# A change to a kernel

A Trainium2 kernel in raw Bass. Each change is traced through the code before it is run; then its result is given, and at the end why.

## The inputs

The reference program's inputs, by name, type and shape:

~~~text
L0_attn_x: float32 [8, 1024, 256]
L0_attn_Wq: float32 [16, 256, 16]
L0_attn_Wk: float32 [16, 256, 16]
L0_attn_Wv: float32 [16, 256, 16]
L0_ffn_Wg: float32 [256, 1024]
L0_ffn_bg: float32 [1024]
L0_ffn_Wu: float32 [256, 1024]
L0_ffn_bu: float32 [1024]
L0_ffn_Wd: float32 [1024, 256]
L0_ffn_bd: float32 [256]
L0_ffn_Wq: float32 [256, 512]
L0_ffn_keys: float32 [4, 64, 2, 64]
L0_ffn_down_embed: float32 [1024, 256]
L0_ffn_up_embed: float32 [1024, 256]
L1_attn_wq: float32 [128, 256]
L1_attn_wk: float32 [128, 256]
L1_attn_wv: float32 [128, 256]
L1_attn_wo: float32 [256, 128]
L1_ffn_Wm: float32 [256, 256]
L1_ffn_bm: float32 [256]
L1_ffn_expert_emb: float32 [32, 16]
L1_ffn_W1: float32 [16, 32, 128]
L1_ffn_b1: float32 [16, 128]
L1_ffn_W2: float32 [16, 128, 32]
L1_ffn_b2: float32 [16, 32]
L1_ffn_Wo: float32 [256, 256]
L1_ffn_bo: float32 [256]
~~~

## The kernel

This version passes the check below. Parts that the changes do not touch are left out, as marked.

~~~python
from contextlib import ExitStack
import numpy as np
import concourse.bass as bass
from concourse import mybir
F32 = mybir.dt.float32
BF16 = mybir.dt.bfloat16
F32R = mybir.dt.float32r
ALU = mybir.AluOpType
ACT = mybir.ActivationFunctionType
AX = mybir.AxisListType
P = 128
D = 256
DC = D // P
T = 1024
KT = T // P
BANK = 512
EPS = 1e-5
FAR = -1e30
def wait(engine, sem, value):
    if not isinstance(value, int) or value > 0:
        engine.wait_ge(sem, value)
def load_x(nc, x, X, STATS, B, loads, consts):
    with ExitStack() as ctx:
        loaded = [ctx.enter_context(nc.semaphore(f"x_loaded{b}")) for b in range(B)]
        with nc.Block() as block:
            @block.sync
            def _(sp):
                for b in range(B):
                    sp.dma_start(X[:, KT * b:KT * (b + 1), :],
                                 x[b].rearrange("(t p) d -> p t d", p=P)).then_inc(loaded[b], 16)
                loads(sp)
            @block.gpsimd
            def _(pool):
                consts(pool)
            @block.vector
            def _(dve):
                for b in range(B):
                    dve.wait_ge(loaded[b], 16)
                    for t in range(KT):
                        tile_stats(nc, X, STATS, KT * b + t)
def tile_stats(nc, X, STATS, t):
    nc.vector.bn_stats(STATS[:, t, :], X[:, t, :])
def ln_scales(nc, STATS, MEAN, RS, tag, loads=None, consts=None):
    with ExitStack() as ctx:
# ... lines 45 to 47 left out
        with nc.Block() as block:
            if loads is not None:
                @block.sync
                def _(sp):
                    loads(sp)
            if consts is not None:
                @block.gpsimd
                def _(pool):
                    consts(pool)
            @block.vector
            def _(dve):
# ... lines 59 to 61 left out
                dve.drain()
                nc.vector.tensor_scalar(MEAN[:, :], MEAN[:, :], 0.5, None, ALU.mult)
                nc.vector.tensor_tensor(DM, DM, DM, ALU.mult)
                nc.vector.tensor_scalar(VE, VE, 1.0 / D, EPS, ALU.mult, ALU.add)
                dve.drain()
                nc.vector.scalar_tensor_tensor(out=VE, in0=DM, scalar=0.25, in1=VE,
                                               op0=ALU.mult, op1=ALU.add).then_inc(var_ready, 1)
                dve.wait_ge(sd_ready, 1)
                dve.wait_ge(var_ready, 1)
                nc.vector.reciprocal(R0, SD)
                dve.drain()
                nc.vector.tensor_tensor(R1, R0, R0, ALU.mult)
                dve.drain()
                nc.vector.tensor_tensor(R1, R1, VE, ALU.mult)
                dve.drain()
                nc.vector.tensor_scalar(R1, R1, -0.5, 1.5, ALU.mult, ALU.add)
                dve.drain()
                nc.vector.tensor_tensor(RS[:, :], R0, R1, ALU.mult)
            @block.scalar
            def _(act):
                act.wait_ge(var_ready, 1)
                nc.scalar.activation(SD, VE, ACT.Sqrt).then_inc(sd_ready, 1)
def causal_attention(nc, x, X, STATS, MEAN, RS, B, Wq, Wk, Wv, ident, identb):
# ... lines 85 to 133 stand in the diff
        def sem(name):
            return ctx.enter_context(nc.semaphore(name))
        wq = sb("wq_sb", [P, DC, H, HS])
        wk = sb("wk_sb", [P, DC, H, HS])
        wv = sb("wv_sb", [P, DC, H, HS])
        maskq = sb("mask_query_major", [P, P], BF16)
# ... lines 140 to 172 stand in the diff
        rowmax_ready = sem("rowmax_ready")
        scores_ready = sem("scores_ready")
        probs_ready = sem("probs_ready")
# ... lines 176 to 189 stand in the diff
                    sp.dma_start(dst[:, c, :, :], w[:, c * P:(c + 1) * P, :].rearrange("h p d -> p h d"))\
                      .then_inc(weights_in, 16)
        def consts(pool):
            nc.gpsimd.memset(maskq[:, :], 0.0).then_inc(masks_zeroed, 1)
# ... lines 194 to 482 stand in the diff
    with ExitStack() as ctx:
        PS = [ctx.enter_context(nc.psum_tensor(f"prep{i}", [P, BANK], F32)) for i in range(2)]
        filled = ctx.enter_context(nc.semaphore("prep_filled"))
        copied = ctx.enter_context(nc.semaphore("prep_copied"))
        zeroed = ctx.enter_context(nc.semaphore("prep_zeroed"))
        PAIRS = [(p, r) for p in range(2) for r in range(H // 2)]
        with nc.Block() as block:
            @block.tensor
            def _(pe):
                pe.wait_ge(loaded, 16 * (DC + 3))
                n = 0
                for s, r in PAIRS:
                    wait(pe, copied, n - 1)
                    for c in range(DC):
                        mm = nc.tensor.transpose(PS[n % 2][:, c * P:(c + 1) * P],
                                                 WQ[:, c, s, 2 * r * KD:2 * (r + 1) * KD], ident[:, :])
                    mm.then_inc(filled, 1)
                    n += 1
                for s, r in PAIRS:
                    wait(pe, copied, n - 1)
                    nc.tensor.transpose(PS[n % 2][:, 0:NK],
                                        KY[:, s, 2 * r:2 * (r + 1), :].rearrange("k h n -> k (h n)"),
                                        ident[0:NK, 0:NK]).then_inc(filled, 1)
                    n += 1
                for c in range(DC):
                    wait(pe, copied, n)
# ... lines 509 to 513 left out
                for b in range(NB):
                    wait(pe, copied, n - 1)
# ... lines 516 to 521 left out
            def _(dve):
                nc.vector.memset(KB[:, :, :, :], 0.0)
                dve.drain()
# ... lines 525 to 543 left out
def expert_ffn(nc, X, STATS, MEAN, RS, B, Wg, bg, Wu, bu, Wd, bd, Wq, keys, down, up, ident):
    H, NK, _, KD = keys.shape
# ... lines 546 to 551 left out
    TM = TT * P
    NM = B * KT // TT
    TOPK = 8
    with ExitStack() as ctx:
        def sb(name, shape, dt=F32):
            return ctx.enter_context(nc.sbuf_tensor(name, shape, dt))
        def sem(name):
            return ctx.enter_context(nc.semaphore(name))
# ... lines 560 to 568 left out
        XN = sb("xn0", [P, TT, D])
        XT = sb("xnT0", [P, DC, TM])
        SM = sb("sims", [P, TT, 2, H, NK])
        A = sb("pair_sums", [P, H, NE])
        E = sb("pair_exp", [P, 2, NE])
        S = sb("expert_weight", [P, TT, NE])
# ... lines 575 to 583 left out
        RZ = sb("recip_z", [P, H])
# ... lines 585 to 593 left out
        def loads(sp):
# ... lines 595 to 600 left out
            for dst, src in moves:
                sp.dma_start(dst, src).then_inc(weights_in, 16)
# ... lines 603 to 614 left out
        F = [ctx.enter_context(nc.psum_tensor(f"front0_{i}", [P, BANK], F32)) for i in range(2)]
# ... lines 616 to 619 left out
        xn_ready = sem("xn0_ready")
        front_done = sem("front0_done")
        front_free = sem("front0_free")
# ... lines 623 to 638 left out
        block = ctx.enter_context(nc.Block())
        EXPS_AT = {5: (2, range(0, 2)), 9: (2, range(2, 4)), 11: (3, range(0, 2)), 13: (3, range(2, 4))}
        @block.tensor
        def _(pe):
            pe.wait_ge(weights_in, ALL_IN)
            def turn_xn(m, t):
                k = 2 * TT * m + t
                pe.wait_ge(xn_ready, TT * m + t + 1)
# ... lines 647 to 703 left out
            def outputs(m, following):
                front = {(turn_weights, 0): [(turn_xn, 0), (turn_xn, 1)], (mlp_out, 0): [(turn_xn, 2), (turn_xn, 3)],
# ... lines 706 to 725 left out
        def _(pool):
            pool.wait_ge(weights_in, ALL_IN)
            with pool.Fori(0, NM) as m:
                pool.wait_ge(xn_ready, TT * (m + 1))
                xs = X[:, bass.ds(TT * m, TT), :]
# ... lines 731 to 740 left out
        def _(act):
# ... lines 742 to 744 left out
            def front(m):
# ... lines 746 to 790 left out
        def _(dve):
# ... lines 792 to 797 left out
            def norm(m):
                for t in range(TT):
                    nc.vector.tensor_scalar(XN[:, t, :], X[:, TT * m + t, :], MEAN[:, bass.ds(TT * m + t, 1)],
                                            RS[:, bass.ds(TT * m + t, 1)], ALU.subtract, ALU.mult)\
                      .then_inc(xn_ready, 1)
# ... lines 803 to 850 left out
            def weigh(m, t):
                tok = slice(t * P, (t + 1) * P)
                dve.wait_ge(st_done, TT * m + t + 1)
                nc.vector.tensor_tensor(SD[:, :, tok], SP[:, :, :], SD[:, :, tok], ALU.mult).then_inc(w_ready, 1)
            def add(m, t):
# ... lines 856 to 906 left out
def rotary_attention(nc, X, STATS, MEAN, RS, B, Wq, Wk, Wv, Wo, cos_d, sin_d, ident):
    HD = Wq.shape[0]
    SCALE = 1.0 / float(np.sqrt(HD))
    UNITS = [("x", t) for t in range(KT)] + [("v", 0), ("r", 0, 0, 0), ("v", 1)] + \
            [("r", side, q, swapped) for side in range(2) for q in range(2) for swapped in range(2)][1:]
    UPB = len(UNITS)
    UNITS_AT = [range(0, 4), range(4, 8), range(8, 9), range(9, 11), range(11, 13), range(13, 14),
                range(14, 16), range(16, 17), range(17, 18), range(0), range(0)]
    with ExitStack() as ctx:
        def sb(name, shape, dt=F32):
            return ctx.enter_context(nc.sbuf_tensor(name, shape, dt))
        def sem(name):
            return ctx.enter_context(nc.semaphore(name))
# ... lines 920 to 924 left out
        XN = sb("xn1", [P, KT, D])
        XT = sb("xnT1", [P, DC, T])
        QR = sb("q_turned", [HD, 2, T])
        KR = sb("k_turned", [HD, 2, T])
        RC = sb("rot_cos_part", [HD, BANK])
        RSN = sb("rot_sin_part", [HD, BANK])
        V = sb("values1", [P, 2, KT, HD])
        PQ = sb("probs", [P, 2, T])
        PT = sb("probsT1", [P, 2, KT, P])
# ... lines 934 to 937 left out
        RZ = sb("recip_sum1", [P, 4])
        F = [ctx.enter_context(nc.psum_tensor(f"front1_{i}", [P, BANK], F32)) for i in range(2)]
# ... lines 940 to 944 left out
        front_done = sem("front1_done")
        front_free = sem("front1_free")
        xn_ready = sem("xn1_ready")
# ... lines 948 to 953 left out
        pv_done = sem("pv1_done")
# ... lines 955 to 965 left out
        block = ctx.enter_context(nc.Block())
# ... lines 967 to 1085 left out
            def norm(b, t):
                nc.vector.tensor_scalar(XN[:, t, :], X[:, KT * b + t, :], MEAN[:, bass.ds(KT * b + t, 1)],
                                        RS[:, bass.ds(KT * b + t, 1)], ALU.subtract, ALU.mult).then_inc(xn_ready, 1)
# ... lines 1089 to 1156 left out
    I = W1.shape[2]
    G = P // HD
# ... lines 1159 to 1162 left out
    NM = B * KT // TT
# ... lines 1164 to 1167 left out
    NG = NU // GE
    with ExitStack() as ctx:
        def sb(name, shape, dt=F32):
            return ctx.enter_context(nc.sbuf_tensor(name, shape, dt))
        def sem(name):
            return ctx.enter_context(nc.semaphore(name))
# ... lines 1174 to 1182 left out
        XN = sb("xn2", [P, TT, D])
        XT = sb("xnT2", [P, DC, TM])
        HX = sb("slices", [P, HC, TM])
        PCH = sb("slice_parts", [P, HC, 2, TM], F32R)
        HS = sb("slice_stack", [P, 2, H, TM], F32R)
# ... lines 1188 to 1194 left out
        RZ = sb("gate_recip", [P, TT, H])
# ... lines 1196 to 1214 left out
        xn_ready = sem("xn2_ready")
# ... lines 1216 to 1244 left out
        block = ctx.enter_context(nc.Block())
        FRONT = [("n", 0), ("n", 1), ("x", 0), ("x", 1), ("x", 2), ("x", 3), ("h", 0), ("s", 0), ("h", 1), ("s", 1),
                 ("l", 0), ("m", 0), ("m", 1), ("d", 0), ("r", 0), ("k", 0), ("w", 0), ("g", 0)]
# ... lines 1248 to 1309 left out
            def turn_x(m, t, k):
                pe.wait_ge(xn_ready, TT * m + t + 1)
                pe.wait_ge(misc_free, k + 1)
                for c in range(DC):
                    mm = nc.tensor.transpose(MB[:, c * P:(c + 1) * P], XN[:, t, c * P:(c + 1) * P], ident[:, :])
                mm.then_inc(misc_done, 1)
# ... lines 1316 to 1444 left out
            def norm(m, half, _):
                for t in range(2 * half, 2 * half + 2):
                    nc.vector.tensor_scalar(XN[:, t, :], X[:, TT * m + t, :], MEAN[:, TT * m + t:TT * m + t + 1],
                                            RS[:, TT * m + t:TT * m + t + 1], ALU.subtract, ALU.mult).then_inc(xn_ready, 1)
            def turn_x(m, t, k):
                dve.wait_ge(misc_done, k + 1)
                nc.vector.tensor_copy(XT[:, :, t * P:(t + 1) * P], MB[:, 0:D].rearrange("p (c t) -> p c t", c=DC))\
                  .then_inc(misc_free, 1)
# ... lines 1453 to 1465 left out
            def maxima(m, half, _):
                dve.drain()
                for t in range(2 * half, 2 * half + 2):
                    for h in range(H):
                        nc.vector.max(M8[:, t, h, :], LS[:, t, h, :])
# ... lines 1471 to 1486 left out
            def weigh(m, _, __):
                dve.drain()
                rz = RZ[:, :, :].rearrange("p t h -> p (t h)").unsqueeze(2)
                nc.vector.tensor_tensor(EXP[:, :, :].rearrange("p t (h e) -> p (t h) e", e=E), flat(EX[:, :, :, :]),
                                        rz.to_broadcast([P, TT * H, E]), ALU.mult).then_inc(gates_ready, 1)
# ... lines 1492 to 1562 left out
    B = a["L0_attn_x"].shape[0]
    NT = B * KT
    with ExitStack() as ctx:
        X = ctx.enter_context(nc.sbuf_tensor("x_tiles", [P, NT, D], F32))
        MEAN = ctx.enter_context(nc.sbuf_tensor("ln_mean", [P, NT], F32))
        RS = ctx.enter_context(nc.sbuf_tensor("ln_rstd", [P, NT], F32))
        STATS = ctx.enter_context(nc.sbuf_tensor("ln_stats", [P, NT, 6], F32))
        ident = ctx.enter_context(nc.sbuf_tensor("ident", [P, P], F32))
        identb = ctx.enter_context(nc.sbuf_tensor("ident_bf16", [P, P], BF16))
# ... lines 1572 to 1606 left out
~~~

## The check

Each version is built for the chip and then run in the instruction-level simulator with its race detector on. The run must end, and the outputs must be finite and agree with the reference within bounds. A version can fail by a data race, a semaphore race, a deadlock, NaN or inf, wrong values, a read of memory that it has not written, or a refusal by the build. The simulator fills memory that was never written with NaN and refuses most reads of bytes that still belong to an earlier tile.

## Change 1, to the kernel above

~~~diff
--- before.py
+++ after.py
@@ -85,49 +85,63 @@
     H, HS = Wq.shape[0], Wq.shape[2]
     HH = H // 2
     G = 4
-    PARTS_Q = (0, 0, 1, 1, 0, 2)
-    PARTS_K = (0, 1, 0, 1, 2, 0)
-    K6 = len(PARTS_Q) * HS
-    K9 = K6 + 3
+    NPAIR = HH // 2
+    PARTS_Q = (0, 0, 1)
+    PARTS_K = (0, 1, 0)
+    KR = len(PARTS_Q) * HS
+    KM = KR + 2
     SCALE = 1.0 / float(np.sqrt(D))
-    MAXU = sorted(((h, n, qt, kc) for qt in range(KT) for kc in range(qt // 4 + 1)
-                   for n in (min(2, BANK // min(BANK, (qt + 1) * P - kc * BANK)),) for h in range(0, G, n)),
-                  key=lambda u: (u[0] + u[1], u))
-    SCORES = [(g, kt, j, c) for g in range(2) for kt in range(KT) for j in range(G) for c in range(kt // 4, 2)]
-    def back_pieces():
+    NS = 2 * B
+    MAXB = [((0, 0), (4, 1)), ((1, 0), (5, 1)), ((2, 0),), ((6, 1),), ((3, 0),), ((7, 1),),
+            ((4, 0),), ((5, 0),), ((6, 0),), ((7, 0),)]
+    GROUPS = [(g, c, kt) for g in range(2) for c in range(2) for kt in range(4 * (c + 1))]
+    NG = len(GROUPS)
+    NPT = 4
+    def width(qt, kc):
+        return min(BANK, (qt + 1) * P - kc * BANK)
+    def first_query(c, kt):
+        return max(kt * P - c * BANK, 0)
+    def projections(n):
+        return [("x", n, t) for t in range(KT) if n % 2 == 0] + [("p", n, u) for u in range(4)] if n < NS else []
+    def value_units(n):
+        return [("w", n, q) for q in range(2)] if n < NS else []
+    def maxima(n):
+        if n >= NS:
+            return []
+        return [u for g in range(2) for u in [("m", n, g, pr, i, e) for i in range(len(MAXB)) for pr in range(2)
+                                              for e in range(2)] + [("t", n, g)]]
+    def step(n):
+        cost = {"x": 0.5, "p": 2.4, "w": 0.9, "t": 1.4}
+        fills = value_units(n + 1) + projections(n + 2) + maxima(n + 1)
+        costs = [0.1 + len(MAXB[u[4]]) * width(*MAXB[u[4]][0]) / 960 if u[0] == "m" else cost[u[0]] for u in fills]
+        pieces = []
+        for i, (g, c, kt) in enumerate(GROUPS):
+            w = BANK - first_query(c, kt)
+            pieces += [(("s", NG * n + i, pr), 0.15 + 2 * w / 1000) for pr in range(2)]
+            if NG * n + i > 0:
+                g1, c1, kt1 = GROUPS[i - 1]
+                pieces.append((("v", NG * n + i - 1), 0.5 * (BANK - first_query(c1, kt1)) / BANK))
+        total, spent, at, done = sum(w for _, w in pieces), 0.0, 0, 0.0
         out = []
-        for g in range(2):
-            for kt in range(KT + 1):
-                out += [("s", g, kt, j) for j in range(G) if kt < KT]
-                out += [("v", g, kt - 1, c) for c in range((kt - 1) // 4, 2) if kt > 0]
-        return out
-    def projections(hf):
-        return [("x", t) for t in range(KT) if hf == 0] + [("p", u) for u in range(4)]
-    VALUES = [("v", q) for q in range(2)]
-    MAXIMA = [u for g in range(2) for u in [("m", g, *m) for m in MAXU] + [("t", g)]]
-    BACK = back_pieces()
-    FIRST_MAX = 15
-    OUT_AT = len(BACK) // 2 + 9
-    def filling(next_hf, third_hf):
-        after = [[] for _ in BACK]
-        if next_hf is not None:
-            head = VALUES + (projections(third_hf) if third_hf is not None else [])
-            for i, u in enumerate(head):
-                after[i].append(u)
-            cost = [100 + (u[3] * min(BANK, (u[4] + 1) * P - u[5] * BANK) if u[0] == "m" else BANK) for u in MAXIMA]
-            columns = [200 + T - p[2] * P if p[0] == "s" else
-                       300 + 4 * ((p[3] + 1) * BANK - max(p[2] * P, p[3] * BANK)) for p in BACK]
-            done, spent, at = 0, 0, FIRST_MAX
-            for u, c in zip(MAXIMA, cost):
-                while done * sum(cost) < spent * sum(columns[FIRST_MAX:]):
-                    done += columns[at]
-                    at += 1
-                after[min(at, len(BACK) - 1)].append(u)
-                spent += c
-        after[OUT_AT].append(("o", 0))
-        after[-1].append(("o", 1))
-        return after
-    NPT = 8
+        for j, (piece, w) in enumerate(pieces):
+            out.append(piece)
+            spent += w
+            if piece[0] == "v" and GROUPS[piece[1] % NG][2] == 0 and piece[1] > 0:
+                out.append(("o", phase(piece[1]) - 1))
+            while j >= 2 and at < len(fills) and (done * total <= spent * sum(costs) or fills[at][5:] == (1,)):
+                out.append(fills[at])
+                done += costs[at]
+                at += 1
+        return out + fills[at:]
+    def phase(i):
+        n, (g, c, _) = i // NG, GROUPS[i % NG]
+        return 4 * n + 2 * g + c
+    ORDER = projections(0) + value_units(0) + projections(1) + maxima(0)
+    for n in range(NS):
+        ORDER += step(n)
+    ORDER += [("v", NG * NS - 1), ("o", 4 * NS - 1)]
+    FRONT = [u for u in ORDER if u[0] in "xpwmto"]
+    KF = {u: k for k, u in enumerate(FRONT)}
     with ExitStack() as ctx:
         def sb(name, shape, dt=F32):
             return ctx.enter_context(nc.sbuf_tensor(name, shape, dt))
@@ -140,33 +154,31 @@
         maskk = sb("mask_key_major", [P, P], BF16)
         XT = sb("xnT", [P, DC, T])
         V = sb("values", [P, 2, KT, HH, 32])
-        QS = sb("q_stack", [P, 2, HH, T], BF16)
-        KS = sb("k_stack", [P, 2, HH, T], BF16)
-        PT = sb("probsT", [P, NPT, T])
-        REM = sb("split_rest", [P, BANK])
-        PC = sb("split_parts", [P, 2, 3, BANK], BF16)
-        M2 = sb("maxima", [P, HH, KT, 2])
+        QS = sb("q_stack", [P, 2, NPAIR, T], F32R)
+        KS = sb("k_stack", [P, 2, NPAIR, T], F32R)
+        PT = sb("probsT", [P, NPT, G, BANK])
+        PC = sb("split_parts", [P, 2, 2, BANK], F32R)
+        M2 = sb("maxima", [P, HH, 2 * KT])
         NM = sb("row_max", [P, 2, G * KT])
-        MREM = sb("max_rest", [G * KT, P])
-        MP = sb("max_parts", [G * KT, 3, P], BF16)
-        OS = sb("outT", [P, 2 * BANK])
+        MP = sb("max_parts", [G * KT, 2, P], F32R)
+        OS = sb("outT", [P, 2, BANK])
         RZ = sb("recip_sum", [P, 4, G])
-        XN = OS[:, 0:2 * D].rearrange("p (s d) -> p s d", s=2)
-        ON = REM[:, 0:4 * G * HS].rearrange("p (t j d) -> p t j d", t=4, j=G)
+        XN = OS[:, 0, :].rearrange("p (s d) -> p s d", s=2)
+        ON = OS[:, :, 0:4 * G * HS].rearrange("p a (t j d) -> p a t j d", t=4, j=G)
+        assert all(KF["x", n, KT - 1] < KF["o", 4 * (n - 2)] for n in range(2, NS, 2))
         F = [ctx.enter_context(nc.psum_tensor(f"front{i}", [P, BANK], F32)) for i in range(3)]
-        ST = [ctx.enter_context(nc.psum_tensor(f"scoresT{i}", [P, BANK], F32)) for i in range(3)]
-        PV = ctx.enter_context(nc.psum_tensor("pv", [P, 2 * BANK], F32))
-        part_d = nc.dram_tensor("split_scratch", [2, 2, 3, P, T], BF16).ap()
-        max_d = nc.dram_tensor("max_scratch", [2, 2, 3, G * KT, P], BF16).ap()
+        ST = [ctx.enter_context(nc.psum_tensor(f"scoresT{i}", [P, 2, BANK], F32)) for i in range(2)]
+        PV = ctx.enter_context(nc.psum_tensor("pv", [P, BANK], F32))
+        part_d = nc.dram_tensor("split_scratch", [2, 2, 2, P, T], F32).ap()
+        max_d = nc.dram_tensor("max_scratch", [2, 2, 2, G * KT, P], F32).ap()
         weights_in = sem("weights_in")
         consts_ready = sem("consts_ready")
         masks_zeroed = sem("masks_zeroed")
         xn_ready = sem("xn_ready")
         front_done = sem("front_done")
         front_free = sem("front_free")
-        parts_ready = sem("parts_ready")
         parts_stored = [sem(f"parts_stored{i}") for i in range(2)]
-        stacks_in = sem("stacks_in")
+        stacks_in = [sem(f"stacks_in{hf}") for hf in range(2)]
         maxp_ready = sem("maxp_ready")
         maxp_stored = sem("maxp_stored")
         maxrows_in = [sem(f"maxrows_in{g}") for g in range(2)]
@@ -176,14 +188,6 @@
         pv_done = sem("pv_done")
         out_ready = sem("out_ready")
         outs_added = sem("outs_added")
-        UPB = KT + 2 * (2 + 4 + len(MAXIMA) + 4)
-        SPB = 2 * len(SCORES)
-        VPB = 4 * KT
-        AHEAD = 512
-        def stack_released(n):
-            return 2 + 2 * KT * (n - 1)
-        def used_before(n):
-            return not isinstance(n, int) or n >= 2
         def loads(sp):
             for w, dst in ((Wq, wq), (Wk, wk), (Wv, wv)):
                 for c in range(DC):
@@ -194,289 +198,257 @@
             nc.gpsimd.memset(maskk[:, :], 0.0).then_inc(masks_zeroed, 1)
             nc.gpsimd.memset(V[:, :, :, :, HS:32], 0.0).then_inc(masks_zeroed, 1)
             pool.wait_ge(masks_zeroed, 3)
-            nc.gpsimd.memset(KS[K6:K9, :, :, :], 1.0).then_inc(consts_ready, 1)
-            pool.wait_ge(consts_ready, 1)
+            for e in range(2):
+                nc.gpsimd.memset(KS[64 * e + 32:64 * e + 64, :, :, :].bitcast(F32), 1.0).then_inc(consts_ready, 1)
+            pool.wait_ge(consts_ready, 2)
             nc.gpsimd.affine_select(out=maskq[:, :], in_=maskq[:, :], compare_op=ALU.is_ge, fill=FAR,
                                     base=0, pattern=[[-1, P]], channel_multiplier=1).then_inc(consts_ready, 1)
             nc.gpsimd.affine_select(out=maskk[:, :], in_=maskk[:, :], compare_op=ALU.is_ge, fill=FAR,
                                     base=0, pattern=[[1, P]], channel_multiplier=-1).then_inc(consts_ready, 1)
             nc.gpsimd.memset(V[:, :, :, :, HS:HS + 1], 1.0).then_inc(consts_ready, 1)
+            pool.wait_ge(consts_ready, 5)
         load_x(nc, x, X, STATS, B, loads, consts)
         ln_scales(nc, STATS, MEAN, RS, "a0")
         block = ctx.enter_context(nc.Block())
         @block.sync
         def _(sp):
-            def store_parts(b, hf):
-                n = 2 * b + hf
-                for side in range(2):
-                    for c in range(2):
-                        sp.wait_ge(parts_ready, 4 * n + 2 * side + c + 1)
-                        sp.dma_start(part_d[hf, side, :, :, c * BANK:(c + 1) * BANK].rearrange("s r t -> r s t"),
-                                     PC[:, c, :, :]).then_inc(parts_stored[c], 16)
-            def load_stacks(b, hf):
-                n = 2 * b + hf
+            def store_parts(n):
+                for u in range(4):
+                    side, c = divmod(u, 2)
+                    sp.wait_ge(front_free, KF["p", n, u] + 1)
+                    sp.dma_start(part_d[n % 2, side, :, :, c * BANK:(c + 1) * BANK].rearrange("s r t -> r s t"),
+                                 PC[:, c, :, :].bitcast(F32)).then_inc(parts_stored[c], 16)
+            def row_maxima(n):
+                hf = n % 2
+                for g in range(2):
+                    sp.wait_ge(maxp_ready, 2 * n + g + 1)
+                    sp.dma_start(max_d[hf, g].rearrange("s r t -> r s t"), MP[:, :, :].bitcast(F32)).then_inc(maxp_stored, 16)
+                    sp.wait_ge(maxp_stored, 16 * (2 * n + g + 1))
+                    rows = max_d[hf, g].rearrange("s (i e t) q -> e s i (t q)", i=2, e=2)
+                    for e in range(2):
+                        sp.dma_start(QS[64 * e + KR:64 * e + KM, hf, 2 * g:2 * g + 2, :].bitcast(F32), rows[e])\
+                          .then_inc(maxrows_in[g], 16)
+            store_parts(0)
+            store_parts(1)
+            row_maxima(0)
+            for n in range(1, NS):
+                if n + 1 < NS:
+                    store_parts(n + 1)
+                row_maxima(n)
+        @block.gpsimd
+        def _(pool):
+            for n in range(NS):
+                hf = n % 2
                 for c in range(2):
-                    sp.wait_ge(parts_stored[c], 16 * 2 * (n + 1))
-                if used_before(n):
-                    sp.wait_ge(pv_done, stack_released(n))
+                    pool.wait_ge(parts_stored[c], 16 * 2 * (n + 1))
+                if n >= 2:
+                    pool.wait_ge(scores_ready, 2 * NG * (n - 1))
                 for side, (parts, stack) in enumerate(((PARTS_Q, QS), (PARTS_K, KS))):
                     for s, part in enumerate(parts):
-                        sp.dma_start(stack[HS * s:HS * (s + 1), hf, :, :],
-                                     part_d[hf, side, part].rearrange("(h d) t -> d h t", d=HS))\
-                          .then_inc(stacks_in, 16)
-            def maxima(b, hf):
-                for g in range(2):
-                    m = 2 * (2 * b + hf) + g
-                    sp.wait_ge(maxp_ready, m + 1)
-                    sp.dma_start(max_d[hf, g].rearrange("s r t -> r s t"), MP[:, :, :]).then_inc(maxp_stored, 16)
-                    sp.wait_ge(maxp_stored, 16 * (m + 1))
-                    sp.dma_start(QS[K6:K9, hf, G * g:G * (g + 1), :],
-                                 max_d[hf, g].rearrange("s (h t) q -> s h (t q)", h=G)).then_inc(maxrows_in[g], 16)
-            store_parts(0, 0)
-            load_stacks(0, 0)
-            store_parts(0, 1)
-            maxima(0, 0)
-            if B > 1:
-                with sp.Fori(0, B - 1) as b:
-                    load_stacks(b, 1)
-                    store_parts(b + 1, 0)
-                    maxima(b, 1)
-                    load_stacks(b + 1, 0)
-                    store_parts(b + 1, 1)
-                    maxima(b + 1, 0)
-            load_stacks(B - 1, 1)
-            maxima(B - 1, 1)
+                        rows = part_d[hf, side, part].rearrange("(i e d) t -> e d i t", e=2, d=HS)
+                        for e in range(2):
+                            at = 64 * e + HS * s
+                            pool.dma_start(stack[at:at + HS, hf, :, :].bitcast(F32), rows[e]).then_inc(stacks_in[hf], 16)
         @block.tensor
         def _(pe):
-            pe.sem_inc(pv_done, 2)
             pe.wait_ge(weights_in, 16 * 3 * DC)
-            pe.wait_ge(consts_ready, 4)
-            def fill(unit, base, k, b, hf):
-                kind = unit[0]
-                n = 2 * b + hf
-                if kind == "o":
-                    return turn_out(b, base, k, hf, unit[1])
-                if kind == "x":
-                    pe.wait_ge(xn_ready, KT * b + unit[1] + 1)
-                elif unit == ("p", 0) and hf == 0:
-                    pe.wait_ge(front_free, AHEAD + base + k + 3)
-                elif unit == MAXIMA[0]:
-                    pe.wait_ge(stacks_in, 16 * 12 * (n + 1))
-                elif kind == "t":
-                    pe.wait_ge(rowmax_ready, 2 * n + unit[1] + 1)
-                pe.wait_ge(front_free, AHEAD + base + k + 1)
-                bank = F[k % 3]
-                if kind == "x":
-                    t = unit[1]
+            pe.wait_ge(consts_ready, 5)
+            def bank_free(k):
+                wait(pe, front_free, k - 2)
+            def turn_x(k, n, t):
+                pe.wait_ge(xn_ready, KT * (n // 2) + t + 1)
+                bank_free(k)
+                for c in range(DC):
+                    mm = nc.tensor.transpose(F[k % 3][:, c * P:(c + 1) * P], XN[:, t % 2, c * P:(c + 1) * P], ident[:, :])
+                mm.then_inc(front_done, 1)
+            def values(k, n, q):
+                bank_free(k)
+                hf = n % 2
+                for t in range(4):
                     for c in range(DC):
-                        mm = nc.tensor.transpose(bank[:, c * P:(c + 1) * P], XN[:, t % 2, c * P:(c + 1) * P], ident[:, :])
-                elif kind == "v":
-                    for t in range(4):
-                        for c in range(DC):
-                            tok = slice((4 * unit[1] + t) * P, (4 * unit[1] + t + 1) * P)
-                            mm = nc.tensor.matmul(bank[:, t * P:(t + 1) * P], XT[:, c, tok],
-                                                  wv[:, c, HH * hf:HH * (hf + 1), :], start=(c == 0), stop=(c == DC - 1))
-                elif kind == "p":
-                    side, q = divmod(unit[1], 2)
-                    for c in range(DC):
-                        mm = nc.tensor.matmul(bank[:, :], (wq, wk)[side][:, c, HH * hf:HH * (hf + 1), :],
-                                              XT[:, c, q * BANK:(q + 1) * BANK], start=(c == 0), stop=(c == DC - 1))
-                elif kind == "m":
-                    _, g, h0, heads, qt, kc = unit
-                    w = min(BANK, (qt + 1) * P - kc * BANK)
-                    diag = kc == qt // 4
-                    for i in range(heads):
-                        h = G * g + h0 + i
-                        mm = nc.tensor.matmul(bank[:, i * w:(i + 1) * w], QS[0:K6, hf, h, qt * P:(qt + 1) * P],
-                                              KS[0:K6, hf, h, kc * BANK:kc * BANK + w], start=True, stop=not diag)
-                        if diag:
-                            mm = nc.tensor.matmul(bank[:, (i + 1) * w - P:(i + 1) * w], identb[:, :], maskq[:, :],
-                                                  start=False, stop=True)
-                elif kind == "t":
-                    mm = nc.tensor.transpose(bank[0:G * KT, 0:P], NM[:, unit[1], :], ident[:, :])
+                        mm = nc.tensor.matmul(F[k % 3][:, t * P:(t + 1) * P], XT[:, c, (4 * q + t) * P:(4 * q + t + 1) * P],
+                                              wv[:, c, HH * hf:HH * (hf + 1), :], start=(c == 0), stop=(c == DC - 1))
                 mm.then_inc(front_done, 1)
-                return k + 1
-            def turn_out(b, base, k, hf, g):
-                pe.wait_ge(out_ready, 4 * b + 2 * hf + g + 2)
-                for c in range(2):
-                    pe.wait_ge(front_free, AHEAD + base + k + 1)
-                    for t in range(4):
-                        mm = nc.tensor.transpose(F[k % 3][:, t * P:(t + 1) * P],
-                                                 OS[:, (4 * c + t) * P:(4 * c + t + 1) * P], ident[:, :])
-                    mm.then_inc(front_done, 1)
-                    k += 1
-                return k
-            def scores(b, hf, g, kt, j):
-                h = G * g + j
-                if kt == 0 and j == 0:
-                    pe.wait_ge(maxrows_in[g], 16 * (2 * b + hf + 1))
-                for c in range(kt // 4, 2):
-                    i = SCORES.index((g, kt, j, c)) + hf * len(SCORES)
-                    pe.wait_ge(probs_ready, SPB * b + i + 1)
-                    bank = ST[i % 3]
-                    q0 = max(kt * P, c * BANK)
-                    at = q0 - c * BANK
-                    diag = c == kt // 4
-                    mm = nc.tensor.matmul(bank[:, at:BANK], KS[0:K9, hf, h, kt * P:(kt + 1) * P],
-                                          QS[0:K9, hf, h, q0:(c + 1) * BANK], start=True, stop=not diag)
-                    if diag:
-                        mm = nc.tensor.matmul(bank[:, at:at + P], identb[:, :], maskk[:, :], start=False, stop=True)
-                    mm.then_inc(scores_ready, 1)
-            def values(b, hf, g, kt, c):
-                x = ((2 * hf + g) * KT + kt) * G
-                if c == kt // 4:
-                    pe.wait_ge(probs_ready, SPB * b + hf * len(SCORES) + SCORES.index((g, kt, G - 1, 1)) + 4)
-                    if kt == 0:
-                        pe.wait_ge(out_ready, 4 * b + 2 * hf + g + 1)
-                q0 = max(kt * P, c * BANK)
+            def project(k, n, u):
+                side, q = divmod(u, 2)
+                hf = n % 2
+                if u == 0:
+                    pe.wait_ge(front_free, k)
+                bank_free(k)
+                for c in range(DC):
+                    mm = nc.tensor.matmul(F[k % 3][:, :], (wq, wk)[side][:, c, HH * hf:HH * (hf + 1), :],
+                                          XT[:, c, q * BANK:(q + 1) * BANK], start=(c == 0), stop=(c == DC - 1))
+                mm.then_inc(front_done, 1)
+            def score_rows(k, n, g, pr, i, e):
+                hf, q = n % 2, 2 * g + pr
+                w, parts = width(*MAXB[i][0]), MAXB[i]
+                diag = parts[0][1] == parts[0][0] // 4
+                def product(a, e):
+                    qt, kc = parts[a]
+                    rows = slice(64 * e, 64 * e + KR)
+                    return nc.tensor.matmul(F[(k - 1 + e) % 3][:, a * w:(a + 1) * w], QS[rows, hf, q, qt * P:(qt + 1) * P],
+                                            KS[rows, hf, q, kc * BANK:kc * BANK + w], start=True, stop=not diag,
+                                            tile_position=(64 * e, 0))
+                if (g, pr, i, e) == (0, 0, 0, 0):
+                    pe.wait_ge(stacks_in[hf], 16 * 12 * (n // 2 + 1))
+                bank_free(k)
+                k += 1 - e
+                if len(parts) == 1:
+                    mm = product(0, e)
+                    if not diag:
+                        mm.then_inc(front_done, 1)
+                for a in range(len(parts)) if diag and e == 1 else ():
+                    if len(parts) > 1:
+                        product(a, 0)
+                        product(a, 1)
+                    for e in range(2):
+                        mm = nc.tensor.matmul(F[(k - 1 + e) % 3][:, (a + 1) * w - P:(a + 1) * w], identb[:, :], maskq[:, :],
+                                              start=False, stop=True)
+                        if a == len(parts) - 1:
+                            mm.then_inc(front_done, 1)
+            def turn_maxima(k, n, g):
+                pe.wait_ge(rowmax_ready, 2 * n + g + 1)
+                bank_free(k)
+                nc.tensor.transpose(F[k % 3][0:G * KT, 0:P], NM[:, g, :], ident[:, :]).then_inc(front_done, 1)
+            def turn_out(k, ph):
+                pe.wait_ge(out_ready, ph + 1)
+                bank_free(k)
+                for t in range(4):
+                    mm = nc.tensor.transpose(F[k % 3][:, t * P:(t + 1) * P], OS[:, ph % 2, t * P:(t + 1) * P], ident[:, :])
+                mm.then_inc(front_done, 1)
+            front = {"x": turn_x, "w": values, "p": project, "m": score_rows, "t": turn_maxima, "o": turn_out}
+            def scores(i, pr):
+                n, (g, c, kt) = i // NG, GROUPS[i % NG]
+                hf, q = n % 2, 2 * g + pr
+                if (c, kt, pr) == (0, 0, 0):
+                    pe.wait_ge(maxrows_in[g], 16 * 2 * (n + 1))
+                wait(pe, probs_ready, 2 * i + pr - 1)
+                bank = ST[pr]
+                at = first_query(c, kt)
+                diag = c == kt // 4
+                for e in range(2):
+                    rows = slice(64 * e, 64 * e + KM)
+                    mm = nc.tensor.matmul(bank[:, e, at:BANK], KS[rows, hf, q, kt * P:(kt + 1) * P],
+                                          QS[rows, hf, q, c * BANK + at:(c + 1) * BANK], start=True, stop=not diag,
+                                          tile_position=(64 * e, 0))
+                for e in range(2) if diag else ():
+                    mm = nc.tensor.matmul(bank[:, e, at:at + P], identb[:, :], maskk[:, :], start=False, stop=True)
+                mm.then_inc(scores_ready, 1)
+            def weigh(i):
+                n, (g, c, kt) = i // NG, GROUPS[i % NG]
+                pe.wait_ge(probs_ready, 2 * i + 2)
+                if kt == 0:
+                    wait(pe, out_ready, phase(i))
+                at = first_query(c, kt)
                 for j in range(G):
-                    mm = nc.tensor.matmul(PV[32 * j:32 * (j + 1), q0:(c + 1) * BANK], V[:, hf, kt, G * g + j, :],
-                                          PT[:, (x + j) % NPT, q0:(c + 1) * BANK],
-                                          start=(kt == 0), stop=(kt == 4 * c + 3), tile_position=(0, 32 * j))
-                if c == 1:
-                    mm.then_inc(pv_done, 1)
-            def step(b, hf, base, k, following, third):
-                for piece, after in zip(BACK, filling(following[1], third[1])):
-                    if piece[0] == "s":
-                        scores(b, hf, *piece[1:])
-                    else:
-                        values(b, hf, *piece[1:])
-                    for unit in after:
-                        k = fill(unit, base, k, *((b, hf) if unit[0] == "o" else third if unit[0] in "xp" else following))
-                return k
-            k0 = 0
-            for unit in projections(0) + VALUES:
-                k0 = fill(unit, 0, k0, 0, 0)
-            for unit in projections(1):
-                k0 = fill(unit, 0, k0, 0, 1)
-            for unit in MAXIMA:
-                k0 = fill(unit, 0, k0, 0, 0)
-            if B > 1:
-                with pe.Fori(0, B - 1) as b:
-                    k = step(b, 0, UPB * b, k0, (b, 1), (b + 1, 0))
-                    k = step(b, 1, UPB * b, k, (b + 1, 0), (b + 1, 1))
-                    assert k == k0 + UPB and UPB % 3 == 0 and SPB % 3 == 0
-            k = step(B - 1, 0, UPB * (B - 1), k0, (B - 1, 1), (None, None))
-            step(B - 1, 1, UPB * (B - 1), k, (None, None), (None, None))
+                    mm = nc.tensor.matmul(PV[32 * j:32 * (j + 1), at:BANK], V[:, n % 2, kt, G * g + j, :],
+                                          PT[:, i % NPT, j, at:BANK], start=(kt == 0), stop=(kt == 4 * c + 3),
+                                          tile_position=(0, 32 * j))
+                mm.then_inc(pv_done, 1)
+            for unit in ORDER:
+                if unit[0] == "s":
+                    scores(*unit[1:])
+                elif unit[0] == "v":
+                    weigh(*unit[1:])
+                else:
+                    front[unit[0]](KF[unit], *unit[1:])
         @block.scalar
         def _(act):
-            act.sem_inc(probs_ready, 3)
-            act.sem_inc(out_ready, 1)
-            with act.Fori(0, B) as b:
-                for i, (g, kt, j, c) in enumerate(SCORES + SCORES):
-                    g += i // len(SCORES) * 2
-                    x = (g * KT + kt) * G + j
-                    act.wait_ge(scores_ready, SPB * b + i + 1)
-                    if j == 0 and c == kt // 4:
-                        act.wait_ge(pv_done, VPB * b + x // G + 1)
-                    q0 = max(kt * P, c * BANK)
-                    nc.scalar.activation(PT[:, x % NPT, q0:(c + 1) * BANK], ST[i % 3][:, q0 - c * BANK:BANK], ACT.Exp,
+            def copy_out(ph):
+                act.wait_ge(pv_done, NG * (ph // 4) + (4, 12, 16, 24)[ph % 4])
+                if ph >= 2:
+                    act.wait_ge(outs_added, ph - 1)
+                n = ph // 4 + 2
+                if ph % 8 == 0 and n < NS:
+                    act.wait_ge(front_done, KF["x", n, KT - 1] + 1)
+                nc.scalar.activation(OS[:, ph % 2, :], PV[:, :], ACT.Copy).then_inc(out_ready, 1)
+            for i in range(NG * NS):
+                g, c, kt = GROUPS[i % NG]
+                at = first_query(c, kt)
+                for pr in range(2):
+                    act.wait_ge(scores_ready, 2 * i + pr + 1)
+                    if pr == 0:
+                        wait(act, pv_done, i - NPT + 1)
+                    nc.scalar.activation(PT[:, i % NPT, 2 * pr:2 * pr + 2, at:BANK], ST[pr][:, :, at:BANK], ACT.Exp,
                                          scale=SCALE).then_inc(probs_ready, 1)
-                    if (kt, j, c) != (KT - 1, G - 1, 1):
-                        continue
-                    act.wait_ge(pv_done, VPB * b + (g + 1) * KT + 2)
-                    act.wait_ge(outs_added, 4 * b + g + 1)
-                    nc.scalar.activation(OS[:, :], PV[:, :], ACT.Copy).then_inc(out_ready, 1)
+                if kt == 0 and i > 0:
+                    copy_out(phase(i) - 1)
+            copy_out(4 * NS - 1)
         @block.vector
         def _(dve):
-            dve.sem_inc(front_free, AHEAD + 3)
-            dve.sem_inc(outs_added, 1)
-            nc.vector.memset(M2[:, :, :, :], -3e38)
+            nc.vector.memset(M2[:, :, :], -3e38)
+            dve.drain()
             def norm(b, t):
-                nc.vector.tensor_scalar(XN[:, t % 2, :], X[:, KT * b + t, :], MEAN[:, bass.ds(KT * b + t, 1)],
-                                        RS[:, bass.ds(KT * b + t, 1)], ALU.subtract, ALU.mult).then_inc(xn_ready, 1)
-            def empty(unit, base, k, b, hf):
-                kind = unit[0]
-                n = 2 * b + hf
-                if kind == "o":
-                    return add_out(b, base, k, hf, unit[1])
-                bank = F[k % 3]
-                if kind == "x" and unit[1] == 0:
-                    norm(b, 0)
-                    norm(b, 1)
-                if kind == "v" and unit[1] == 0 and used_before(n):
-                    dve.wait_ge(pv_done, stack_released(n))
-                dve.wait_ge(front_done, base + k + 1)
-                if kind == "x":
-                    t = unit[1]
-                    nc.vector.tensor_copy(XT[:, :, t * P:(t + 1) * P], bank[:, 0:D].rearrange("p (c t) -> p c t", c=DC))\
-                      .then_inc(front_free, 1)
-                    if t + 2 < KT:
-                        norm(b, t + 2)
-                elif kind == "v":
-                    nc.vector.tensor_copy(V[:, hf, 4 * unit[1]:4 * unit[1] + 4, :, 0:HS],
-                                          bank[:, :].rearrange("p (t h d) -> p t h d", t=4, h=HH)).then_inc(front_free, 1)
-                elif kind == "p":
-                    u = unit[1]
-                    pc = PC[:, u % 2, :, :]
-                    wait(dve, parts_stored[u % 2], 16 * (2 * n + u // 2))
-                    nc.vector.tensor_copy(pc[:, 0, :], bank[:, :])
+                at = KT * b + t
+                nc.vector.tensor_scalar(XN[:, t % 2, :], X[:, at, :], MEAN[:, at:at + 1], RS[:, at:at + 1],
+                                        ALU.subtract, ALU.mult).then_inc(xn_ready, 1)
+            def turn_x(k, n, t):
+                if t == 0:
+                    norm(n // 2, 0)
+                    norm(n // 2, 1)
+                dve.wait_ge(front_done, k + 1)
+                nc.vector.tensor_copy(XT[:, :, t * P:(t + 1) * P], F[k % 3][:, 0:D].rearrange("p (c t) -> p c t", c=DC))\
+                  .then_inc(front_free, 1)
+                if t + 2 < KT:
+                    norm(n // 2, t + 2)
+            def values(k, n, q):
+                if q == 0 and n >= 2:
+                    dve.wait_ge(pv_done, NG * (n - 1))
+                dve.wait_ge(front_done, k + 1)
+                nc.vector.tensor_copy(V[:, n % 2, 4 * q:4 * q + 4, :, 0:HS],
+                                      F[k % 3][:, :].rearrange("p (t h d) -> p t h d", t=4, h=HH)).then_inc(front_free, 1)
+            def project(k, n, u):
+                c = u % 2
+                wait(dve, parts_stored[c], 16 * (2 * n + u // 2))
+                dve.wait_ge(front_done, k + 1)
+                nc.vector.tensor_copy(PC[:, c, 0, :], F[k % 3][:, :])
+                dve.drain()
+                nc.vector.tensor_tensor(PC[:, c, 1, :], F[k % 3][:, :], PC[:, c, 0, :].bitcast(F32), ALU.subtract)\
+                  .then_inc(front_free, 1)
+            def row_max(k, n, g, pr, i, e):
+                h = G * g + 2 * pr + e
+                w, parts = width(*MAXB[i][0]), len(MAXB[i])
+                at = [2 * qt + kc for qt, kc in MAXB[i]]
+                dst = M2[:, h, at[0]:at[-1] + 1:max(at[-1] - at[0], 1)]
+                dve.wait_ge(front_done, k + 1)
+                nc.vector.tensor_reduce(dst, F[k % 3][:, 0:parts * w].rearrange("p (a k) -> p a k", a=parts), AX.X, ALU.max)\
+                  .then_inc(front_free, 1)
+                if (pr, i, e) == (1, len(MAXB) - 1, 1):
                     dve.drain()
-                    nc.vector.tensor_tensor(REM[:, :], bank[:, :], pc[:, 0, :], ALU.subtract).then_inc(front_free, 1)
+                    both = M2[:, G * g:G * (g + 1), :].rearrange("p h (t c) -> p h t c", c=2)
+                    nc.vector.tensor_tensor(NM[:, g, :].rearrange("p (h t) -> p h t", h=G), both[:, :, :, 0],
+                                            both[:, :, :, 1], ALU.max).then_inc(rowmax_ready, 1)
+            def turn_maxima(k, n, g):
+                wait(dve, maxp_stored, 16 * (2 * n + g))
+                dve.wait_ge(front_done, k + 1)
+                turned = F[k % 3][0:G * KT, 0:P]
+                nc.vector.tensor_scalar(MP[:, 0, :], turned, -1.0, None, ALU.mult)
+                dve.drain()
+                nc.vector.scalar_tensor_tensor(out=MP[:, 1, :], in0=turned, scalar=-1.0, in1=MP[:, 0, :].bitcast(F32),
+                                               op0=ALU.mult, op1=ALU.subtract).then_inc(front_free, 1)
+                dve.drain()
+                dve.sem_inc(maxp_ready, 1)
+            def add_out(k, ph):
+                n, g, c = ph // 4, ph // 2 % 2, ph % 2
+                b, hf = divmod(n, 2)
+                dve.wait_ge(front_done, k + 1)
+                o = F[k % 3][:, :].rearrange("p (t j e) -> p t j e", t=4, j=G)
+                nc.vector.reciprocal(RZ[:, :, :], o[:, :, :, HS])
+                dve.drain()
+                nc.vector.tensor_tensor(ON[:, ph % 2], o[:, :, :, 0:HS], RZ[:, :, :].unsqueeze(3).to_broadcast([P, 4, G, HS]),
+                                        ALU.mult).then_inc(front_free, 1)
+                dve.drain()
+                cols = slice((hf * HH + g * G) * HS, (hf * HH + (g + 1) * G) * HS)
+                tiles = slice(KT * b + 4 * c, KT * b + 4 * c + 4)
+                nc.vector.tensor_tensor(X[:, tiles, cols], X[:, tiles, cols],
+                                        ON[:, ph % 2].rearrange("p t j d -> p t (j d)"), ALU.add).then_inc(outs_added, 1)
+                if (hf, g) == (1, 1):
                     dve.drain()
-                    nc.vector.tensor_copy(pc[:, 1, :], REM[:, :])
-                    dve.drain()
-                    nc.vector.tensor_tensor(pc[:, 2, :], REM[:, :], pc[:, 1, :], ALU.subtract).then_inc(parts_ready, 1)
-                elif kind == "m":
-                    _, g, h0, heads, qt, kc = unit
-                    w = min(BANK, (qt + 1) * P - kc * BANK)
-                    hs = slice(G * g + h0, G * g + h0 + heads)
-                    nc.vector.tensor_reduce(M2[:, hs, qt, kc], bank[:, 0:heads * w].rearrange("p (h k) -> p h k", h=heads),
-                                            AX.X, ALU.max).then_inc(front_free, 1)
-                    if unit[2:] == MAXU[-1]:
-                        dve.drain()
-                        nc.vector.tensor_tensor(NM[:, g, :].rearrange("p (h t) -> p h t", h=G),
-                                                M2[:, G * g:G * (g + 1), :, 0], M2[:, G * g:G * (g + 1), :, 1],
-                                                ALU.max).then_inc(rowmax_ready, 1)
-                elif kind == "t":
-                    wait(dve, maxp_stored, 16 * (2 * n + unit[1]))
-                    turned = bank[0:G * KT, 0:P]
-                    nc.vector.tensor_scalar(MP[:, 0, :], turned, -1.0, None, ALU.mult)
-                    dve.drain()
-                    nc.vector.scalar_tensor_tensor(out=MREM[:, :], in0=turned, scalar=-1.0, in1=MP[:, 0, :],
-                                                   op0=ALU.mult, op1=ALU.subtract).then_inc(front_free, 1)
-                    dve.drain()
-                    nc.vector.tensor_copy(MP[:, 1, :], MREM[:, :])
-                    dve.drain()
-                    nc.vector.tensor_tensor(MP[:, 2, :], MREM[:, :], MP[:, 1, :], ALU.subtract).then_inc(maxp_ready, 1)
-                return k + 1
-            def add_out(b, base, k, hf, g):
-                for c in range(2):
-                    dve.wait_ge(front_done, base + k + 1)
-                    o = F[k % 3][:, :].rearrange("p (t j e) -> p t j e", t=4, j=G)
-                    nc.vector.reciprocal(RZ[:, :, :], o[:, :, :, HS])
-                    dve.drain()
-                    nc.vector.tensor_tensor(ON, o[:, :, :, 0:HS], RZ[:, :, :].unsqueeze(3).to_broadcast([P, 4, G, HS]),
-                                            ALU.mult).then_inc(front_free, 1)
-                    dve.drain()
-                    cols = slice((hf * HH + g * G) * HS, (hf * HH + (g + 1) * G) * HS)
-                    xs = X[:, bass.ds(KT * b + 4 * c, 4), cols]
-                    add = nc.vector.tensor_tensor(xs, xs, ON.rearrange("p t j d -> p t (j d)"), ALU.add)
-                    k += 1
-                add.then_inc(outs_added, 1)
-                return k
-            def step(b, hf, base, k, following, third):
-                for after in filling(following[1], third[1]):
-                    for unit in after:
-                        k = empty(unit, base, k, *((b, hf) if unit[0] == "o" else third if unit[0] in "xp" else following))
-                if hf == 1:
-                    dve.drain()
-                    for t in range(KT):
-                        tile_stats(nc, X, STATS, KT * b + t)
-                return k
-            k0 = 0
-            for unit in projections(0) + VALUES:
-                k0 = empty(unit, 0, k0, 0, 0)
-            for unit in projections(1):
-                k0 = empty(unit, 0, k0, 0, 1)
-            for unit in MAXIMA:
-                k0 = empty(unit, 0, k0, 0, 0)
-            if B > 1:
-                with dve.Fori(0, B - 1) as b:
-                    k = step(b, 0, UPB * b, k0, (b, 1), (b + 1, 0))
-                    k = step(b, 1, UPB * b, k, (b + 1, 0), (b + 1, 1))
-            k = step(B - 1, 0, UPB * (B - 1), k0, (B - 1, 1), (None, None))
-            step(B - 1, 1, UPB * (B - 1), k, (None, None), (None, None))
+                    for t in range(4):
+                        tile_stats(nc, X, STATS, KT * b + 4 * c + t)
+            front = {"x": turn_x, "w": values, "p": project, "m": row_max, "t": turn_maxima, "o": add_out}
+            for unit in FRONT:
+                front[unit[0]](KF[unit], *unit[1:])
 def expert_weights(nc, WQ, KY, DN, loaded, MT, DT, WQT, KB, ident):
     NK, _, H, KD = KY.shape
     NB = DN.shape[1]
~~~

### Trace

1. Diff inventory, in order.
- Plan: parts drop from 6 to 3; KR=48, KM=50 with HS=16. Heads go in pairs (NPAIR=4). MAXB, GROUPS (NG=24), ORDER, FRONT and KF are new.
- Buffers: QS, KS, PC and MP become F32R; PT is 4 slots; OS has two halves, which XN and ON overlay; REM and MREM are gone.
- PSUM: F is 3 banks, ST is 2×2, PV is 1.
- Semaphores: `parts_ready` is removed, `stacks_in` is split by half, and the biased starting counts are gone.
- Engines: stack loads move to Pool, loops are unrolled, and PE, ACT, DVE and SP are rewritten.

2. Space. PSUM: 3+4+1 = 8 banks, exactly the eight that exist. SBUF per partition: QS and KS were 2·8·1024·2 = 32 KiB each and are 2·4·1024·4 = 32 KiB now. PT stays at 32 KiB. PC goes from 6 to 8 KiB while REM gives back 2 KiB. M2 is unchanged, MREM (512 B) goes, and MP grows by 256 B. Growth is not positive.

3. Does the schedule's own assert hold: `KF["x", n, KT - 1] < KF["o", 4 * (n - 2)]`? In step(0), o0 follows v4, piece index 16. Fill costs: w 1.8, x 4, p 9.6, maxima 2·(4·5.8+1.4)=49.2, sum 64.6. Pieces total about 53. Before x7 the cost done is 1.8+3.5=5.3, so x7 needs spent ≥ 4.35. After s0, s0, s1, s1, v0 the spend is 2.348+1.836+0.5=4.68, at index 4. x7 therefore lands well before o0. Later even steps carry one extra v in front and still hold.

4. Front bank ring. Each x, w, p, m, t and o increments `front_done` once and `front_free` once. Unit k waits for `front_free >= k-2`, which is the release of k-3. The deferred m units: e=0 of a two-part diagonal unit emits nothing, and e=1 then writes F[k-1] and F[k] and increments twice. This needs adjacent numbers; `fills[at][5:] == (1,)` forces e=1 directly after e=0, and "o" is appended only outside that while. For a single diagonal part, e=0 issues its product and e=1 issues its product plus both masks, again two increments.

5. Maxima shapes. (0,0)+(4,1): both w=128; (1,0)+(5,1): both 256, filling 512; (2,0) and (6,1): 384. Destination slices 0:10:9 → {0,9} and 2:12:9 → {2,11} match 2qt+kc. Unwritten entries keep -3e38. The final unit (1,9,1) drains before NM reads M2.

6. Row tiles. The Trainium skill's PSUM page says two row tiles may not write one bank together. In `scores`, e=0 goes to `bank[:, 0]` and e=1 to `bank[:, 1]`, separate banks. In `product`, the two go to F[k-1] and F[k]. Masks use all rows, overlap both row groups and sit behind the products; matmuls complete in program order according to the TensorE page, so one increment on the last covers both. Rows 64e..64e+50 fit a 64-row tile at 0 or 64. In a two-part bank the second `start=True` comes after the first part's mask, so cleared bits hurt nothing.

7. Stack contents. `"(i e d) t -> e d i t"` puts head 2i+e at partitions 64e, pair i; scores use q=2g+pr, so j=2pr+e, matching `PT[:, ..., 2 * pr:2 * pr + 2]`. KS ones cover 32..63 and 96..127; the third part overwrites 32..47 and 96..111, leaving 48, 49 and 112, 113. Pool ends consts with wait 5, counting 2+2+1. QS rows 48 and 49 come from max_d, where NM's (h t) is read as (i e t). Every row read is written.

8. Stack semaphores. Each n issues 2·3·2=12 DMAs on `stacks_in[hf]`, waited at 192·(n//2+1). For n=2 Pool waits `scores_ready >= 48`, all scores of n=0, so QS and KS reads are over and PE's earlier wait has passed. `parts_stored[c]` reaches 32(n+1). DVE waits 16(2n+u//2) before rewriting PC, so only one store per c is in flight. `store_parts` waits `KF["p", n, u] + 1`, incremented by the write of part 1; the drain before it covers part 0. This replaces `parts_ready`.

9. Is DRAM scratch overwritten too early? Store n=2 rewrites part_d[0]; PE waited for stacks 0 at m(0), before p(2), and DVE's release follows. For n=3, m(1) is in step 0 and p(3) in step 1. max_d has the same chain through `maxrows_in`, two DMAs per (n,g), 32(n+1).

10. MP signalling: `dve.drain()` then `dve.sem_inc(maxp_ready, 1)`. A sequencer increment is no completion signal by itself. The drain stands between and waits for the engine to go idle; this relies on the stream holding at the drain. The Trainium skill recommends putting the increment on the drain itself, so this is a residual doubt, not an established race.

11. ST, PT and PV. Scores(i,pr) waits 2i+pr-1, the exp of i-1 on that pr. ACT waits `pv_done >= i-3` for slot i%4. Phase ends 4, 12, 16, 24 match group lengths 4, 8, 4, 8. `weigh` with kt=0 waits `out_ready >= phase`, and kt=0 starts all 512 columns. Last step: v(NG·NS-1), then the final o; ACT's final copy waits for NG·NS.

12. OS shared by XN and ON. copy_out(0) waits for x(2,7). Could this lock? It stands after exp 4; PE needs it only at v4, because s5 needs counts 9 and 10, already given. x7 comes before v4, so there is no cycle. copy_out(ph) waits `outs_added >= ph-1`, freeing half ph%2. Norm for n=4 in step 2 follows add_out(6) in step 1 on DVE, whose `front_done` wait covers PE's reads.

13. V and XT. w(2) waits `pv_done >= 24`; v23 is the third piece of step 1 and fills start at j=2, so it is already issued. x(n+2) overwrites XT only after w(n+1); `front_done` orders that. p u=0 waits for all copies.

14. Output. ON is drained before the X add; statistics for tiles 4c..4c+3 follow a drain after (1,1), the last head group.

15. Values. Three products hi·hi, hi·lo, lo·hi in F32R omit only lo·lo; the negated max has two parts. F32R writes followed by bitcast DMAs keep the bits. The Trainium skill gives no F32R product error; an F32R split already stands in the gate kernel (`slice_parts`), so gross error is unlikely.

16. Weighing. No printed line gives a race, cycle or unwritten read. The riskiest new access is XN laid over OS[:, 0], closed by `act.wait_ge(front_done, KF["x", n, KT - 1] + 1)` and `outs_added`. Smaller doubts are the separate `sem_inc` after the drain and builder rules for F32R with row tiles. The forecast is a pass.

Verdict before the run: it passes the check (chance of passing: 77 in 100).

### Result

The version passed the check. It also gave the right result on a Trainium2 chip.

## Why change 1 passed

A near version failed with a data race:

~~~text
RaceCondition: Serialization hazard (Pool instruction with Q7 core 2 writing SBUF partitions 32-47 then Pool instruction with Q7 core 0 writing SBUF partitions 32-47): the earlier instruction is Pool instruction #12 and engine Pool is only synchronized with Pool instructions through #9 when the current instruction issues; two Q7 cores both reading, or both writing, the same 16 SBUF partitions at the same time can corrupt data and hang the Pool engine (seen on trn2 hardware). Make the Pool engine wait for the earlier instruction's completion before it issues the current one.
Earlier instruction:
[cut]
~~~

From that version to this one (the hunks that bear on the fault; 4 others are left out):

~~~diff
--- before.py
+++ after.py
@@ -198,7 +198,8 @@
             nc.gpsimd.memset(maskk[:, :], 0.0).then_inc(masks_zeroed, 1)
             nc.gpsimd.memset(V[:, :, :, :, HS:32], 0.0).then_inc(masks_zeroed, 1)
+            pool.wait_ge(masks_zeroed, 3)
             for e in range(2):
                 nc.gpsimd.memset(KS[64 * e + 32:64 * e + 64, :, :, :].bitcast(F32), 1.0).then_inc(consts_ready, 1)
-            pool.wait_ge(masks_zeroed, 3)
+            pool.wait_ge(consts_ready, 2)
             nc.gpsimd.affine_select(out=maskq[:, :], in_=maskq[:, :], compare_op=ALU.is_ge, fill=FAR,
                                     base=0, pattern=[[-1, P]], channel_multiplier=1).then_inc(consts_ready, 1)
~~~

The easiest place to break was `consts` on Pool. The change splits one KS memset starting at partition 96 into two, at 32 and 96, among operands that start at partition 0. Q7 cores are counted from the operand's start. A start-0 memset therefore gives partitions 32-47 to core 2, while `KS[64 * e + 32:64 * e + 64, ...]` with e=0 gives them to core 0.

The rule is the message's: two cores must not write the same 16 partitions without a completion wait between. The Trainium skill's GPSIMD page supports it by saying that consecutive Pool instructions are no barrier between cores.

The near version issued the KS memsets before `pool.wait_ge(masks_zeroed, 3)`. Its message names core 2, then core 0, on partitions 32-47. The pair is likely the V padding memset (#12) and the first KS memset.

This version puts that wait first. `pool.wait_ge(consts_ready, 2)` then separates both KS memsets from the start-0 `affine_select` calls, a conflict the shown message does not reach (not run). The two KS memsets share no partitions, and what follows in `consts` starts at 0, so each core keeps its own. The kernel before the change had the same shape: `masks_zeroed` 3 before KS, `consts_ready` 1 after it.

The trace in hindsight. The forecast was right. No single step decided it; the absence of any found fault did. The Pool core hazard was never tested: step 7 only counts "2+2+1" for the final wait and omits the waits of 3 and 2 around the KS memsets.

Step 16 is false in "the riskiest new access is XN laid over OS[:, 0]": the kernel before the change already laid XN over `OS[:, 0:2 * D]`, the same 512 columns; only the waits and ON's place are new.

The other numbers recount correctly. The build and check settle step 16's doubt about F32R with row tiles. For step 10's `sem_inc` after a drain, and step 15's guess about F32R error, the simulator and the chip both gave right results.

To carry over. When a change moves or splits a Pool compute instruction so that its operand starts at another partition than its neighbours', work out which Q7 core serves each group of 16 partitions, and look for a completion wait on both sides of it.
